# A change to a kernel

A Trainium2 kernel in Tile for eight cores. Each change is traced through the code before it is run; then its result is given, and at the end why.

## The reference

~~~python
import numpy as np
import jax
import jax.numpy as jnp
def _softmax(x, axis=-1):
    return jax.nn.softmax(x, axis=axis)
def _gelu(x):
    return jax.nn.gelu(x, approximate=True)
def _silu(x):
    return jax.nn.silu(x)
def _sigmoid(x):
    return jax.nn.sigmoid(x)
def _layernorm(x, axis=-1, eps=1e-05):
    m = jnp.mean(x, axis=axis, keepdims=True)
    v = jnp.var(x, axis=axis, keepdims=True)
    return (x - m) / jnp.sqrt(v + eps)
def _scatter_add(tgt, idx, src, axis=0):
    return tgt.at[idx].add(src)
def _segment_sum(src, seg, n):
    return jax.ops.segment_sum(src, seg, n)
kernel_name = 'mk_adj_resnorm_d2_adj_r2_0a1044'
def setup_float32(seed: int=0):
    np.random.seed(seed)
    _w = jnp.asarray
    def _rec_inputs():
        import jax
        import jax.numpy as jnp
        _gk = jax.random.key(0)
        x = -0.000125 + 0.9999 * jax.random.normal(jax.random.fold_in(_gk, 1), (128, 128, 128), jnp.float32)
        _w = (1.0 + jnp.arange(128, dtype=jnp.float32)) ** (-0.5)
        _w = _w / _w.mean()
        _pij = jnp.clip(0.03125 * _w[:, None] * _w[None, :], 0.0, 1.0)
        _a = jax.random.uniform(jax.random.fold_in(_gk, 2), (128, 128)) < _pij
        _a = jnp.logical_or(_a, jnp.swapaxes(_a, -1, -2))
        _a = jnp.logical_or(_a, jnp.eye(128, dtype=bool))
        _af = _a.astype(jnp.float32)
        _af = _af * jax.random.uniform(jax.random.fold_in(_gk, 3), (128, 128), jnp.float32, 0.05, 0.000488281)
        adj = _af
        return (x, adj)
    x, adj = _rec_inputs()
    def _L0_gnn_setup():
        import jax, jax.numpy as jnp
        import numpy as np
        B, T, D, H = (64, 1024, 128, 128)
        MAX_SKIP = 4
        def _lstm_last(Wih, Whh, bih, bhh, xs):
            N, _, Hd = xs.shape
            bias = bih + bhh
            def step(carry, x_t):
                h, c = carry
                g = x_t @ Wih.T + h @ Whh.T + bias
                i, f, gg, o = jnp.split(g, 4, axis=-1)
                c = jax.nn.sigmoid(f) * c + jax.nn.sigmoid(i) * jnp.tanh(gg)
                h = jax.nn.sigmoid(o) * jnp.tanh(c)
                return ((h, c), None)
            init = (jnp.zeros((N, Hd), xs.dtype), jnp.zeros((N, Hd), xs.dtype))
            (h_last, _), _ = jax.lax.scan(step, init, jnp.swapaxes(xs, 0, 1))
            return h_last
        key = jax.random.key(0)
        ks = jax.random.split(key, 8)
        s = 0.05
        x = jax.random.normal(ks[0], (B, T, D), jnp.float32)
        adj = jax.random.uniform(ks[1], (T, T), jnp.float32) / T
        Wg0 = jax.random.normal(ks[2], (D, H), jnp.float32) * s
        bg0 = jnp.zeros((H,), jnp.float32)
        Wg1 = jax.random.normal(ks[3], (H, H), jnp.float32) * s
        bg1 = jnp.zeros((H,), jnp.float32)
        Wih = jax.random.normal(ks[4], (MAX_SKIP, 4 * H, H), jnp.float32) * s
        Whh = jax.random.normal(ks[5], (MAX_SKIP, 4 * H, H), jnp.float32) * s
        bih = jax.random.normal(ks[6], (MAX_SKIP, 4 * H), jnp.float32) * s
        bhh = jax.random.normal(ks[7], (MAX_SKIP, 4 * H), jnp.float32) * s
        return dict(x=x, adj=adj, Wg0=Wg0, bg0=bg0, Wg1=Wg1, bg1=bg1, Wih=Wih, Whh=Whh, bih=bih, bhh=bhh)
    _L0_gnn_all = _L0_gnn_setup()
    _L0_gnn_in = {k: v for k, v in _L0_gnn_all.items() if k in ('Wg0', 'bg0', 'Wg1', 'bg1', 'Wih', 'Whh', 'bih', 'bhh')}
    del _L0_gnn_all
    def _L1_gnn_setup():
        import jax, jax.numpy as jnp
        import numpy as np
        B, J, F_IN, F_OUT = (8192, 17, 128, 128)
        key = jax.random.key(0)
        k1, k2, k3, k4 = jax.random.split(key, 4)
        gain = 1.414
        bound = gain * np.sqrt(6.0 / (F_IN + F_OUT))
        W = jax.random.uniform(k2, (3, F_IN, F_OUT), dtype=jnp.float32, minval=-bound, maxval=bound)
        stdv = 1.0 / np.sqrt(F_OUT)
        bias = jax.random.uniform(k4, (F_OUT,), dtype=jnp.float32, minval=-stdv, maxval=stdv)
        return {'x': jax.random.normal(k1, (B, J, F_IN), dtype=jnp.float32), 'W': W, 'adj': jax.random.uniform(k3, (J, J), dtype=jnp.float32), 'bias': bias}
    _L1_gnn_all = _L1_gnn_setup()
    _L1_gnn_in = {k: v for k, v in _L1_gnn_all.items() if k in ('W', 'bias')}
    del _L1_gnn_all
    return {'x': x, 'adj': adj, 'L0_gnn_Wg0': _L0_gnn_in['Wg0'], 'L0_gnn_bg0': _L0_gnn_in['bg0'], 'L0_gnn_Wg1': _L0_gnn_in['Wg1'], 'L0_gnn_bg1': _L0_gnn_in['bg1'], 'L0_gnn_Wih': _L0_gnn_in['Wih'], 'L0_gnn_Whh': _L0_gnn_in['Whh'], 'L0_gnn_bih': _L0_gnn_in['bih'], 'L0_gnn_bhh': _L0_gnn_in['bhh'], 'L1_gnn_W': _L1_gnn_in['W'], 'L1_gnn_bias': _L1_gnn_in['bias']}
def reference_float32(x, adj, L0_gnn_Wg0, L0_gnn_bg0, L0_gnn_Wg1, L0_gnn_bg1, L0_gnn_Wih, L0_gnn_Whh, L0_gnn_bih, L0_gnn_bhh, L1_gnn_W, L1_gnn_bias):
    import jax
    import jax.numpy as jnp
    def _L0_gnn_ref(x, adj, Wg0, bg0, Wg1, bg1, Wih, Whh, bih, bhh):
        import jax, jax.numpy as jnp
        import numpy as np
        B, T, D, H = (64, 1024, 128, 128)
        MAX_SKIP = 4
        def _lstm_last(Wih, Whh, bih, bhh, xs):
            N, _, Hd = xs.shape
            bias = bih + bhh
            def step(carry, x_t):
                h, c = carry
                g = x_t @ Wih.T + h @ Whh.T + bias
                i, f, gg, o = jnp.split(g, 4, axis=-1)
                c = jax.nn.sigmoid(f) * c + jax.nn.sigmoid(i) * jnp.tanh(gg)
                h = jax.nn.sigmoid(o) * jnp.tanh(c)
                return ((h, c), None)
            init = (jnp.zeros((N, Hd), xs.dtype), jnp.zeros((N, Hd), xs.dtype))
            (h_last, _), _ = jax.lax.scan(step, init, jnp.swapaxes(xs, 0, 1))
            return h_last
        h = jax.nn.relu(jnp.einsum('ts,bsh->bth', adj, x @ Wg0 + bg0))
        h = jax.nn.relu(jnp.einsum('ts,bsh->bth', adj, h @ Wg1 + bg1))
        Bv, Tv, Hd = h.shape
        for p in range(1, MAX_SKIP + 1):
            nw = Tv // p
            wins = h[:, :nw * p, :].reshape(Bv * nw, p, Hd)
            last = _lstm_last(Wih[p - 1], Whh[p - 1], bih[p - 1], bhh[p - 1], wins)
            idx = jnp.arange(nw) * p + (p - 1)
            h = h.at[:, idx, :].set(last.reshape(Bv, nw, Hd))
        return h
    def _L1_gnn_ref(x, W, adj, bias):
        import jax, jax.numpy as jnp
        import numpy as np
        B, J, F_IN, F_OUT = (8192, 17, 128, 128)
        adj_0 = jnp.diag(jnp.diagonal(adj))
        adj_1 = jnp.triu(adj, k=1)
        adj_2 = jnp.tril(adj, k=-1)
        h = jnp.einsum('bjf,kfo->kbjo', x, W)
        out = jnp.einsum('ij,bjo->bio', adj_0, h[0]) + jnp.einsum('ij,bjo->bio', adj_1, h[1]) + jnp.einsum('ij,bjo->bio', adj_2, h[2])
        return out + bias[None, None, :]
    x = _layernorm(x + _L0_gnn_ref(x, adj, L0_gnn_Wg0, L0_gnn_bg0, L0_gnn_Wg1, L0_gnn_bg1, L0_gnn_Wih, L0_gnn_Whh, L0_gnn_bih, L0_gnn_bhh), axis=-1)
    x = _layernorm(x + _L1_gnn_ref(x, L1_gnn_W, adj, L1_gnn_bias), axis=-1)
    return x
_drawn_inputs = setup_float32
def setup_float32(seed=0):
    import zlib
    import numpy as np
    out = dict(_drawn_inputs(seed))
    spreads = {'L0_gnn_bg0': (0.0, 0.8), 'L0_gnn_bg1': (0.0, 0.8)}
    factors = {'L0_gnn_Wg0': 8.0,
     'L0_gnn_Wg1': 8.0,
     'L0_gnn_Wih': 8.0,
     'L0_gnn_Whh': 8.0,
     'L0_gnn_bih': 2.76,
     'L0_gnn_bhh': 2.811}
    for name, (base, spread) in spreads.items():
        noise = np.random.default_rng([zlib.crc32(name.encode()), seed]).standard_normal(out[name].shape)
        drawn = base * np.exp(spread * noise) if base else spread * noise
        out[name] = jnp.asarray(drawn.astype(out[name].dtype))
    for name, factor in factors.items():
        out[name] = (out[name] * factor).astype(out[name].dtype)
    return out
def setup_inputs():
    return {k: jnp.asarray(v).astype(jnp.bfloat16) for k, v in setup_float32(0).items()}
def reference(**inputs):
    out = reference_float32(**{k: v.astype(jnp.float32) for k, v in inputs.items()})
    return jax.tree.map(lambda v: v.astype(jnp.bfloat16), out)
~~~

## The kernel

This version passes the check below. Parts that the changes do not touch are left out, as marked.

~~~python
from contextlib import ExitStack
import concourse.bass as bass
import concourse.tile as tile
from concourse import mybir
from concourse.libnrt import (
    TRN2_NUM_CORES_PER_NODE,
    PhysicalAddress,
    get_dma_mask_from_physical,
    logical_to_physical_core_id,
)
from concourse.kernels.custom_comms.operand import DstId, remote_transfer
from concourse.masks import make_identity
BF = mybir.dt.bfloat16
F32 = mybir.dt.float32
ALU = mybir.AluOpType
ACT = mybir.ActivationFunctionType
P = 128
NB = 16
HB = 4
# ... lines 20 to 25 stand in the diff
LAT = {PE: 0.20, AC: 0.14, DV: 0.13, PO: 0.14, SP: 0.0, DM: 1.3}
class Bank:
    def __init__(self, kind="bank"):
        self.kind = kind
        self.readers = 0
        self.idx = None
        self.done = []
class Op:
    def __init__(self, impl, deps, alloc, free, off, name, at):
        self.impl, self.deps, self.alloc, self.free, self.off, self.name, self.at = impl, deps, alloc, free, off, name, at
        self.succ = []
        self.bl = 0.0
        self.end = None
        self.start = 0.0
        self.eng = None
class Sched:
# ... lines 42 to 48 stand in the diff
        for d in deps:
            d.succ.append(o)
        for b in free:
# ... lines 52 to 93 stand in the diff
                b.idx = min((v, i) for i, v in enumerate(banks[b.kind]) if v is not None)[1]
                banks[b.kind][b.idx] = None
            for b in o.free:
                b.done.append(o.end + LAT[e])
                if len(b.done) == b.readers:
                    banks[b.kind][b.idx] = max(b.done)
# ... lines 100 to 105 stand in the diff
        assert len(order) == len(self.ops)
        order.sort(key=lambda o: o.start)
        return order
    @staticmethod
    def fill(order, fn):
        res, work, busy = [], [], 0.0
        for o in order:
            if o.eng == PE:
                while o.start - busy > 0.13:
                    d = 0.11 * (2.0 if busy < COLD else 1.0)
                    if busy >= COLD:
                        used = sum(max(0.0, e - max(s, busy - 3.4)) for s, e in work)
                        if used > FILL * 3.4:
                            busy += 0.05
                            continue
                    x = Op({PE: (d, fn)}, (), (), (), 0.0, "fill", 0.0)
                    x.eng, x.start, x.end = PE, busy, busy + d
                    res.append(x)
                    work.append((x.start, x.end))
                    busy += d
                busy = max(busy, o.end)
                work.append((o.start, o.end))
# ... lines 128 to 134 stand in the diff
    return 1.04e-3 * cols + 0.066
def dvb(cols):
    return 0.52e-3 * cols + 0.068
def pol(cols):
    return 1.75e-3 * cols + 0.1
def input_shard_spec():
    return {"x": (("core_a", "core_b", "hbm"), None, None)}
def kernel(tc, ins, outs):
    nc = tc.nc
    out = outs[0]
    NH = NB // HB
    NP = NB // 2
    S = Sched({"bank": 7, "big": 40, "S": 12, "sm": 16})
    V, G, A_, T = nc.vector, nc.gpsimd, nc.scalar, nc.tensor
    with ExitStack() as es:
        cst = es.enter_context(tc.tile_pool(name="cst", bufs=1))
        pp = es.enter_context(tc.tile_pool(name="pp", bufs=1, space=bass.MemoryType.PSUM))
        psum = [pp.tile([P, 512], F32, name=f"bank{i}") for i in range(8)]
        def pb(b, *shape, dt=F32):
            ap = psum[b.idx][:]
            if dt != F32:
                ap = ap.bitcast(dt)
            n = 1
            for v in shape:
                n *= v
            ap = ap[:, 0:n]
            if len(shape) == 2:
                ap = ap.rearrange("p (a b) -> p a b", b=shape[1])
            return ap
        def ct(shape, name, dt=BF):
            return cst.tile(shape, dt, name=name)
        work = {k: [ct([P, n], f"{k}{i}") for i in range(S.pools[k])] for k, n in (("big", 512), ("S", 768), ("sm", 256))}
        every = [ct([P, 8, 2 * P], f"every{h}") for h in range(NP)]
        adj_sb = ct([P, P], "adj_sb")
        x_sb = [ct([P, HB, P], f"x{h}") for h in range(NH)]
        wg0, wg1 = ct([P, P], "wg0"), ct([P, P], "wg1")
        bg0, bg1 = ct([P, P], "bg0"), ct([P, P], "bg1")
        brow = ct([P, 4, P], "brow")
        w1, b1 = ct([P, 3, P], "w1"), ct([1, P], "b1")
        V.memset(bg0[:], 0.0)
        G.memset(brow[:], 0.0)
        wst = {}
        ld = {}
        clock = [1.3]
        def load(eng, key, dst, src, dur):
            eng.dma_start(out=dst, in_=src)
            clock[0] += dur
            ld[key] = S.add({SP: (0.0, None)}, at=clock[0] + 1.0, name=f"ld{key}")
        def xsrc(h):
            return ins["x"][h * HB:(h + 1) * HB].rearrange("b t f -> t b f")
        def wload(eng, nm, p):
            t = ct([P, 4, P], f"st{nm}{p}")
            load(eng, (nm, p), t[:], ins["L0_gnn_" + nm][p].rearrange("(g r) f -> r g f", r=P), 0.73)
# ... lines 188 to 190 left out
        load(nc.sync, "wg0", wg0[:], ins["L0_gnn_Wg0"][:, :], 0.19)
        load(nc.scalar, "bg0", bg0[0:2, :], ins["L0_gnn_bg0"][:].partition_broadcast(2), 0.01)
        load(nc.sync, ("x", 1), x_sb[1][:], xsrc(1), 0.73)
        load(nc.scalar, "wg1", wg1[:], ins["L0_gnn_Wg1"][:, :], 0.19)
        load(nc.scalar, "bg1", bg1[:], ins["L0_gnn_bg1"][:].partition_broadcast(P), 0.19)
        wload(nc.sync, "Wih", 0)
        for j, nm in enumerate(("bih", "bhh")):
            load(nc.sync, nm, brow[4 * j:4 * j + 4], ins["L0_gnn_" + nm].rearrange("p (g r) -> g p r", r=P), 0.03)
        load(nc.sync, ("x", 2), x_sb[2][:], xsrc(2), 0.73)
        wload(nc.sync, "Wih", 1)
        wload(nc.sync, "Whh", 1)
        load(nc.sync, ("x", 3), x_sb[3][:], xsrc(3), 0.73)
        for p in (2, 3):
            wload(nc.sync, "Wih", p)
            wload(nc.sync, "Whh", p)
        load(nc.sync, "w1", w1[:], ins["L1_gnn_W"].rearrange("k f o -> f k o"), 0.55)
        load(nc.sync, "b1", b1[:], ins["L1_gnn_bias"][:].unsqueeze(0), 0.01)
        warm = ct([P, 512], "warm")
        V.memset(warm[:], 0.0)
        wa = ct([P, 1], "wa")
        A_.activation(wa[:], warm[:, 0:1], ACT.Sigmoid)
# ... lines 212 to 216 left out
        V.memset(ones[:], 1.0)
        cc = es.enter_context(tc.collective(
            replica_groups=[list(range(8))], shared_outs=[e[:] for e in every], sems=NP))
        def simple(eng, dur, fn, deps=(), **kw):
            return S.add({eng: (dur, fn)}, deps, **kw)
        def evac(cols, fa, fd, deps, bank, dd=None, name="evac"):
            return S.add({AC: (act(cols), fa), DV: (dvp(cols) if dd is None else dd, fd)}, deps, free=[bank], name=name)
        b = Bank()
        adjT = ct([P, P], "adjT")
        o = simple(PE, 0.11, lambda b=b: T.transpose(pb(b, P, dt=BF), adj_sb[:], ident[:]), [ld["adj"]], alloc=[b],
                   name="adjT", at=2.1)
        o_adjT = evac(P, lambda b=b: A_.copy(adjT[:], pb(b, P, dt=BF)), lambda b=b: V.tensor_copy(adjT[:], pb(b, P, dt=BF)),
                      [o], b, 0.14)
        rs = ct([P, HB, P], "rs")
# ... lines 231 to 233 left out
        o = simple(PE, 0.1, lambda b=b: T.matmul(pb(b, P)[0:2], lhsT=ones[:, 0:2], rhs=adjT[:], start=True, stop=True),
                   [o_adjT], alloc=[b], name="rs")
        o = simple(DV, 0.2, lambda b=b: V.tensor_copy(rhi[:], pb(b, P)[0:2]), [o], name="rhi")
        o_rs = simple(DV, 0.66, lambda b=b: V.scalar_tensor_tensor(
            out=rs[0:2], in0=rhi[:].unsqueeze(1).to_broadcast([2, HB, P]), scalar=negp[:, 0:1],
            in1=pb(b, P)[0:2].unsqueeze(1).to_broadcast([2, HB, P]), op0=ALU.mult, op1=ALU.add),
            [o], free=[b], name="rs2")
        sel = ct([P, 4], "sel")
        oh = ct([P, 4, 256], "oh")
        biasT = ct([P, 4, 4], "biasT", F32)
        o_sel = simple(PO, 0.15, lambda: G.tensor_add(sel[:], ident[:, 0:4], ident[:, 4:8]), at=2.5, name="sel")
        o_oh = None
        for k, gate in enumerate((1, 0, 3, 2)):
            o_oh = simple(PO, 0.4, lambda k=k, gate=gate: G.tensor_copy(
                oh[:, k, :], sel[:, gate:gate + 1].to_broadcast([P, 256])), [o_sel, o_oh], name="oh")
        b = Bank()
        def f(b=b):
            for p in range(4):
                T.matmul(pb(b, 4, 4)[:, p, :], lhsT=brow[:, p, :], rhs=sel[:], start=True, stop=True)
        pbias = Bank()
        def f(b=pbias):
            v = pb(b, 4, 4)
            for p in range(4):
                T.matmul(v[:, p, :], lhsT=brow[:, p, :], rhs=sel[:], start=True, stop=True)
        o = simple(PE, 0.1, f, [o_sel, ld["bih"], ld["bhh"]], alloc=[pbias], name="biasT")
        o_bias = simple(DV, 0.1, lambda: V.tensor_copy(biasT[:], pb(pbias, 4, 4)), [o], free=[pbias], name="biasT")
        wT, o_w = {}, {}
        for (nm, p), t in wst.items():
            wt = ct([P, 4, P], f"T{nm}{p}")
            b = Bank()
            def f(b=b, t=t):
                v = pb(b, 4, P, dt=BF)
                for g in range(4):
                    T.transpose(v[:, g, :], t[:, g, :], ident[:])
            o = simple(PE, mm(4, P), f, [ld[nm, p]], alloc=[b], at=2.1, name=f"tr{nm}{p}")
            o_w[nm, p] = evac(512, lambda b=b, wt=wt: A_.copy(wt[:], pb(b, 4, P, dt=BF)),
                              lambda b=b, wt=wt: V.tensor_copy(wt[:], pb(b, 4, P, dt=BF)), [o], b, 0.335, name=f"ev{nm}{p}")
            wT[nm, p] = wt
        xc = [ct([P, HB, P], f"xc{h}") for h in range(NH)]
        o_xc = []
        for h in range(NH):
            src, prev, w = x_sb[h], ld["x", h], P
            while w > 1:
                w //= 2
                dst = ct([P, HB, w], f"sx{h}_{w}", F32)
                prev = simple(PO, 0.18 + 1.75e-3 * HB * w, lambda src=src, dst=dst, w=w: G.tensor_add(
                    dst[:], src[:, :, 0:w], src[:, :, w:2 * w]), [prev], name="sx")
                src = dst
            mx = ct([P, HB], f"mx{h}", F32)
            prev = simple(PO, 0.2, lambda src=src, mx=mx: G.tensor_scalar(
                out=mx[:], in0=src[:, :, 0], scalar1=1.0 / P, scalar2=None, op0=ALU.mult), [prev], name="mx")
            o_xc.append(simple(PO, 1.0, lambda h=h, mx=mx: G.tensor_sub(
                xc[h][:], x_sb[h][:], mx[:].unsqueeze(2).to_broadcast([P, HB, P])), [prev], name="xc"))
# ... lines 287 to 297 left out
        o_late = [simple(PO, 0.05, lambda: G.memset(mhalf[:], -0.5), at=2.5)]
        o_late.append(simple(PO, 0.5, lambda: G.tensor_scalar(out=cen[:], in0=ident[:], scalar1=-1.0 / P, scalar2=None,
                                                              op0=ALU.add), at=2.5))
        o = simple(PO, 0.35, lambda: G.memset(ez[:], 0.0), at=2.5)
        for j in range(2):
            o = simple(PO, 0.18, lambda j=j: G.tensor_copy(ez[:, j, 64:128],
                                                           ident[:].rearrange("p (m j) -> p j m", j=2)[:, j, :]), [o])
        o_late.append(o)
        o_ar = []
        for k, (op, sg_) in enumerate(((ALU.is_equal, 1), (ALU.is_gt, 1), (ALU.is_gt, -1))):
            o = simple(PO, 0.24, lambda k=k, op=op, sg_=sg_: G.affine_select(
                out=am[:, k, :], in_=adjT[:], pattern=[[-sg_, P]], compare_op=op, fill=0.0, base=0,
                channel_multiplier=sg_), [o_adjT])
            o_ar.append(simple(PO, 0.24, lambda k=k: G.tensor_copy(
                ar[:, k], am[:, k, :].rearrange("p (m j) -> p j m", j=2)), [o]))
        ws, wm = ct([P, 3], "ws", F32), ct([P, 3], "wm", F32)
        bs, bm = ct([1, 1], "bs", F32), ct([1, 1], "bm", F32)
        o = simple(DV, 0.47, lambda: V.reduce_sum(ws[:], w1[:], axis=mybir.AxisListType.X), [ld["w1"]])
        o = simple(DV, 0.07, lambda: V.tensor_scalar_mul(wm[:], ws[:], 1.0 / P), [o])
        o_late.append(simple(PO, 0.8, lambda: G.tensor_sub(wc[:], w1[:], wm[:].unsqueeze(2).to_broadcast([P, 3, P])), [o]))
        o = simple(DV, 0.2, lambda: V.reduce_sum(bs[:], b1[:], axis=mybir.AxisListType.X), [ld["b1"]])
        o = simple(DV, 0.07, lambda: V.tensor_scalar_mul(bm[:], bs[:], 1.0 / P), [o])
        o_late.append(simple(DV, 0.3, lambda: V.tensor_scalar(
# ... lines 321 to 357 stand in the diff
        def cell(g, p, xin, o_x, hprev, o_h, cprev, o_c, hout, n, nb, hfree=None, halloc=()):
            first = hprev is None
            at_, oa = {}, {}
            for gate in ((0, 2, 3) if first else (1, 0, 2, 3)):
                bk = Bank()
                t = Work("big")
                def f1(bk=bk, gate=gate):
                    T.matmul(pb(bk, 512)[:, 0:n], lhsT=wT["Wih", p][:, gate, :], rhs=xin, start=True, stop=first)
                def f2(bk=bk, gate=gate):
                    T.matmul(pb(bk, 512)[:, 0:n], lhsT=wT["Whh", p][:, gate, :], rhs=hprev(), start=False, stop=True)
                def f3(bk=bk, gate=gate, t=t):
                    A_.activation(t()[:, 0:n], pb(bk, 512)[:, 0:n], ACT.Tanh if gate == 2 else ACT.Sigmoid,
                                  bias=biasT[:, p, gate:gate + 1])
                o = simple(PE, mm(1, n), f1, [o_w["Wih", p]] + o_x, alloc=[bk], name=f"x{p}")
                if not first:
                    o = simple(PE, mm(1, n), f2, [o, o_w["Whh", p], o_h], free=[hfree], name=f"h{p}")
                oa[gate] = simple(AC, act(n, ptr=True), f3, [o, o_bias], alloc=[t], free=[bk], name=f"a{p}{gate}")
                at_[gate] = t
            c, th = Work("big"), Work("big")
            if first:
                oc = simple(DV, dvb(n), lambda: V.tensor_mul(c()[:, 0:n], at_[0]()[:, 0:n], at_[2]()[:, 0:n]),
                            [oa[0], oa[2]], alloc=[c], free=[at_[0], at_[2]], name="c")
            else:
                u, v = Work("big"), Work("big")
                ou = simple(PO, pol(n), lambda: G.tensor_mul(u()[:, 0:n], at_[1]()[:, 0:n], cprev()[:, 0:n]),
                            [oa[1], o_c], alloc=[u], free=[at_[1], cprev], name="u")
                ov = simple(DV, dvb(n), lambda: V.tensor_mul(v()[:, 0:n], at_[0]()[:, 0:n], at_[2]()[:, 0:n]),
                            [oa[0], oa[2]], alloc=[v], free=[at_[0], at_[2]], name="v")
                oc = simple(DV, dvb(n), lambda: V.tensor_add(c()[:, 0:n], u()[:, 0:n], v()[:, 0:n]), [ou, ov], alloc=[c],
                            free=[u, v], name="c")
            ot = simple(AC, act(n, ps=False), lambda: A_.activation(th()[:, 0:n], c()[:, 0:n], ACT.Tanh), [oc], alloc=[th],
                        free=[c], name="th")
            oh_ = simple(DV, dvb(n), lambda: V.tensor_mul(
                hout(), at_[3]()[:, 0:n].rearrange("p (b w) -> p b w", b=nb),
                th()[:, 0:n].rearrange("p (b w) -> p b w", b=nb)), [ot, oa[3]], alloc=halloc, free=[at_[3], th], name="h")
            return c, oc, oh_
        def cellm(hh, p, xin, o_x, hprev, o_h, cg, o_c, hout, nw, hfree, halloc):
            n = HB * nw
            first = hprev is None
            s0 = 1 if first else 0
            split = 4 if 4 * n <= 512 else 3 if 3 * n <= 512 else 2
            bks = [Bank()] if split == 4 else [Bank(), Bank()]
            order = [(k, gate) for k, gate in enumerate((1, 0, 3, 2)) if k >= s0]
            def gv(lo, hi):
# ... lines 402 to 419 stand in the diff
            ga = [cg] if first else []
            def sv(lo, hi):
                return s_()[:, lo * n:hi * n].rearrange("p (k n) -> p k n", n=n)
            def cv(t):
                return t()[:, 0:2 * n].rearrange("p (k n) -> p k n", n=n)
            def sig(lo, hi, **kw):
                return simple(AC, act((hi - lo) * n), lambda: A_.activation(sv(lo, hi), gv(lo, hi), ACT.Sigmoid), [o],
                              free=[bks[0 if hi <= split else 1]], name=f"S{p}", **kw)
            if split == 2:
                o1 = sig(s0, 2, alloc=[s_])
# ... lines 430 to 439 stand in the diff
                            alloc=[cn], free=[s_, cg], name="c")
            else:
                o3 = simple(DV, dvb(2 * n), lambda: V.tensor_mul(cv(uv), sv(0, 2), cv(cg)), [o1, o2, o_c],
                            alloc=[uv], free=[s_, cg], name="uv")
                oc = simple(DV, dvb(n), lambda: V.tensor_add(cv(cn)[:, 0, :], cv(uv)[:, 0, :], cv(uv)[:, 1, :]), [o3],
                            alloc=[cn], free=[uv], name="c")
            ot = simple(AC, act(n, ps=False), lambda: A_.activation(th()[:, 0:n], cv(cn)[:, 0, :], ACT.Tanh), [oc],
                        alloc=[th], free=[cn], name="th")
            oh_ = simple(DV, dvb(n), lambda: V.tensor_mul(
                hout(), s_()[:, 2 * n:3 * n].rearrange("p (b w) -> p b w", b=HB),
                th()[:, 0:n].rearrange("p (b w) -> p b w", b=HB)), [ot, o1b], alloc=halloc, free=[s_, th], name="h")
# ... lines 451 to 457 stand in the diff
            nw = P // s
            win = H[g][:, HB * (hh % 2):HB * (hh % 2 + 1), 0:nw * s].rearrange("p b (w s) -> p b w s", s=s)
            hp, oh_, oc = None, None, None
            cg = Work("big")
            hw = None
            for k in range(s):
                if k == s - 1:
                    ho = lambda k=k: win[:, :, :, k]
                    ht = None
                else:
                    ht = Work("sm")
                    ho = lambda ht=ht: ht()[:, 0:HB * nw].rearrange("p (b w) -> p b w", b=HB)
                cg, oc, oh_ = cellm(hh, p, win[:, :, :, k], [o], hp, oh_, cg, oc, ho, nw, hw, [ht] if ht else [])
                hp, hw = ho, ht
            return oh_
        def rstd(bk, dep, nm):
# ... lines 474 to 476 left out
            for b in range(2):
                def fd(b=b):
                    V.bn_stats(out=stt[:, b, :], in_=pb(bk, 2, P)[:, b, :])
                    V.bn_aggr(out=mv[:, b, :], in_=stt[:, b, :])
                def fa(b=b):
                    A_.activation(junk[:, b, :], pb(bk, 2, P)[:, b, :], ACT.Square, scale=float(P) ** -0.5,
                                  accum_out=mv[:, b, 1:2])
                os_.append(S.add({DV: (0.34, fd), AC: (0.25, fa)}, [dep], name="bn"))
            o = simple(DV, 0.07, lambda: V.tensor_scalar(out=ve[:], in0=mv[:, :, 1], scalar1=EPS, scalar2=None, op0=ALU.add),
                       os_, name="ve")
            return r, simple(PO, 0.67, lambda: G.tensor_tensor(out=r[:], in0=ve[:], in1=mhalf[:], op=ALU.pow),
                             [o, o_late[0]], name="pow")
        def scaled(dst, bk, r, deps, nm):
            def fd():
                V.tensor_mul(dst[:], pb(bk, 2, P), r[:].unsqueeze(2).to_broadcast([P, 2, P]))
            def fa():
                for b in range(2):
                    A_.activation(dst[:, b, :], pb(bk, 2, P)[:, b, :], ACT.Copy, scale=r[:, b:b + 1])
            return S.add({DV: (dvp(256), fd), AC: (0.5, fa)}, deps, free=[bk], name=nm)
        junk = ct([P, 2, P], "junk")
        def fin(pi, o_h):
            hh, a = divmod(pi, 2)
            g, h = divmod(hh, 2)
            bs_ = 2 * a
            bk = Bank()
            def f1():
                T.matmul(pb(bk, 256), lhsT=ident[:], rhs=xc[hh][:, bs_:bs_ + 2, :].rearrange("p b f -> p (b f)"),
                         start=True, stop=False, skip_group_check=True)
                for b in range(2):
                    T.matmul(pb(bk, 2, P)[:, b, :], lhsT=H[g][:, h * HB + bs_ + b, :], rhs=cen[:], start=False,
                             stop=(b == 1), skip_group_check=True)
            o = simple(PE, mm(1, 256) + mm(2, 128), f1, [o_h, o_xc[hh]] + o_late[:2], alloc=[bk], name="F1")
            r, o2 = rstd(bk, o, f"a{pi}")
            x1 = ct([P, 2, P], f"xn{pi}")
            o_x1 = scaled(x1, bk, r, [o, o2], "x1")
            q = ct([P, 6, 2, 64], f"q{pi}")
            oq = []
            for b in range(2):
                bq = Bank()
                o = simple(PE, mm(1, 384), lambda b=b, bq=bq: T.matmul(
                    pb(bq, 384), lhsT=x1[:, b, :], rhs=ar[:].rearrange("p k j m -> p (k j m)"), start=True, stop=True),
                    [o_x1] + o_ar, alloc=[bq], name="Q")
                oq.append(evac(384, lambda b=b, bq=bq: A_.copy(q[:, :, b, :], pb(bq, 6, 64)),
                               lambda b=b, bq=bq: V.tensor_copy(q[:, :, b, :], pb(bq, 6, 64)), [o], bq, name="qe"))
            bo = Bank()
            def f2():
                T.matmul(pb(bo, 256), lhsT=one0[:], rhs=b1r[:].rearrange("p j o -> p (j o)"), start=True, stop=False,
                         skip_group_check=True)
                for j in range(2):
                    v = pb(bo, 2, P)[:, j, :]
                    T.matmul(v, lhsT=ez[:, j, 64:192], rhs=x1[:, 0, :], start=False, stop=False, skip_group_check=True)
                    T.matmul(v, lhsT=ez[:, j, 0:128], rhs=x1[:, 1, :], start=False, stop=False, skip_group_check=True)
            def f3():
                for j in range(2):
                    v = pb(bo, 2, P)[:, j, :]
                    for k in range(3):
                        T.matmul(v, lhsT=q[:, 2 * k + j, :, :].rearrange("p b m -> p (b m)"), rhs=wc[:, k, :], start=False,
                                 stop=(k == 2), skip_group_check=True)
            o = simple(PE, mm(1, 256) + mm(4, 128), f2, [o_x1] + o_late, alloc=[bo], name="R")
            o = simple(PE, mm(6, 128), f3, [o] + oq, name="O")
            r2, o2 = rstd(bo, o, f"b{pi}")
            ob = ct([P, 2, P], f"ob{pi}")
            o = scaled(ob, bo, r2, [o, o2], "ob")
            def f4():
                for arm in tc.SwitchCoreId([mybir.EngineType.Pool, mybir.EngineType.SP], n=ARMS):
# ... lines 542 to 544 left out
                    mask = get_dma_mask_from_physical(src, dst)
                    pa = PhysicalAddress.from_phys(dst)
                    cc.remote_dma_fused([remote_transfer(
                        dst_ids=[DstId(rid=arm.pa.rid, pnc=pa.pnc)], dma_engine_mask=mask,
                        remote_sem=cc.sems[pi].sem, src=ob[:].rearrange("p b f -> p (b f)"), dst=every[pi][:, rank, :])])
                    if rank == 0:
                        peers = [logical_to_physical_core_id(arm.logical + r, arm.node_id_4, trn_type="TRN2")
                                 for r in range(8)]
                        total = sum(get_dma_mask_from_physical(c, dst).bit_count() for c in peers)
                        cc.wait_inc(cc.sems[pi], total, acquire=[every[pi][:]])
                        to = out.rearrange("(r n b) (m j) f -> n (b m) r (j f)", r=8, b=2, j=2)[pi]
                        nc.sync.dma_start(out=to, in_=every[pi][:])
            o = simple(PO, 0.1, f4, [o], name="send")
# ... lines 558 to 571 stand in the diff
                fn = o.impl[o.eng][1]
                if fn is not None:
                    fn()
~~~

## The check

Each version is built for the chip and then run in the instruction-level simulator with its race detector on. The run must end, and the outputs must be finite and agree with the reference within bounds. A version can fail by a data race, a semaphore race, a deadlock, NaN or inf, wrong values, a read of memory that it has not written, or a refusal by the build. The simulator fills memory that was never written with NaN and refuses most reads of bytes that still belong to an earlier tile. Tile gives a tile its slot at its first write; tiles of one tag take their slots in the order in which the code first writes them, while other ready work may be reordered; a deadlock over slots is found when the kernel is built. The race detector takes semaphore waits and drains, with what follows from them, as order. Queue order serves between TensorE's matmuls and transposes, except in the row-tile case below; on another engine it does not order a compute instruction's write after an earlier compute instruction's read, whatever the distance. It also counts as data races, when nothing orders them, two engines on one PSUM bank and 32-partition quadrant, reads included; two matmuls from different row tiles of one tiling mode into one bank and quadrant; and two Pool instructions in which different Q7 cores both read or both write the same 16 partitions, the cores being counted from each operand's start partition. A wait on an engine's compute instruction covers its earlier compute instructions. Most reads of SBUF or PSUM bytes last written under another tensor's name are refused, padding included.

## Change 1, to the kernel above

~~~diff
--- before.py
+++ after.py
@@ -20,6 +20,9 @@
 EPS = 1e-5
 PE, AC, DV, PO, SP, DM = "PE", "ACT", "DVE", "POOL", "SP", "DMA"
 OFF = (2.4, 7.7, 4.2, -1.0)
+SOFF = {}
+PTR = {1: (2, 3), 2: (), 3: ()}
+PARTS = (2, 2, 1, 1)
 COLD = 5.0
 FILL = 0.6
 ARMS = 512
@@ -42,7 +45,7 @@
     def __init__(self, pools):
         self.ops = []
         self.pools = pools
-        self.off = 0.0
+        self.off = None
     def add(self, impl, deps=(), alloc=(), free=(), name="", at=0.0, off=None):
         deps = [d for d in deps if d is not None]
         o = Op(impl, deps, alloc, free, self.off if off is None else off, name, at)
@@ -52,42 +55,42 @@
             b.readers += 1
         self.ops.append(o)
         return o
-    def solve(self):
+    def solve(self, off):
+        for o in self.ops:
+            o.end = None
+            o.rdy = o.at
+            for b in o.alloc:
+                b.idx, b.done = None, []
         for o in reversed(self.ops):
             dur = min(v[0] for v in o.impl.values())
             o.bl = dur + max([0.15 + s.bl for s in o.succ], default=0.0)
+        for o in self.ops:
+            o.pr = o.bl + off(o.off)
         free_at = {e: 0.0 for e in (PE, AC, DV, PO, SP, DM)}
         banks = {k: [0.0] * n for k, n in self.pools.items()}
         wait = {o: len(o.deps) for o in self.ops}
         pend = [o for o in self.ops if not o.deps]
+        INF = float("inf")
         order = []
         while pend:
-            best = {}
+            avail = {k: sorted(b for b in v if b is not None) for k, v in banks.items()}
+            best, first = {}, {}
             for o in pend:
-                t0 = o.at
-                for k in {b.kind for b in o.alloc}:
-                    av = sorted(b for b in banks[k] if b is not None)
-                    need = sum(b.kind == k for b in o.alloc)
-                    t0 = max(t0, av[need - 1]) if len(av) >= need else None
-                    if t0 is None:
-                        break
-                if t0 is None:
-                    continue
-                cand = None
+                t0 = o.rdy
+                if o.alloc:
+                    av = avail[o.alloc[0].kind]
+                    if len(av) < len(o.alloc):
+                        continue
+                    t0 = max(t0, av[len(o.alloc) - 1])
+                end = INF
                 for e, (dur, _) in o.impl.items():
-                    t = max([t0, free_at[e]] + [d.end + (LAT[d.eng] if d.eng != e or e in (DV, AC, PO) else 0.0)
-                                                for d in o.deps])
-                    if cand is None or t + dur < cand[0]:
-                        cand = (t + dur, t, e)
-                _, t, e = cand
-                best.setdefault(e, []).append((t, o))
-            pick = None
-            for e, lst in best.items():
-                tmin = min(t for t, _ in lst)
-                t, o = max(((t, o) for t, o in lst if t <= tmin + 0.03), key=lambda v: v[1].bl + v[1].off)
-                if pick is None or t < pick[0]:
-                    pick = (t, e, o)
-            t, e, o = pick
+                    te = max(t0, free_at[e])
+                    if te + dur < end:
+                        end, t, e_ = te + dur, te, e
+                best.setdefault(e_, []).append((t, o))
+                first[e_] = min(first.get(e_, INF), t)
+            e = min(first, key=first.get)
+            t, o = max(((t, o) for t, o in best[e] if t <= first[e] + 0.03), key=lambda v: v[1].pr)
             o.eng, o.start, o.end = e, t, t + o.impl[e][0] * (2.0 if e == PE and t < COLD else 1.0)
             free_at[e] = o.end
             for b in o.alloc:
@@ -100,6 +103,7 @@
             pend.remove(o)
             for n in o.succ:
                 wait[n] -= 1
+                n.rdy = max(n.rdy, o.end + (0.0 if e == PE and PE in n.impl else LAT[e]))
                 if not wait[n]:
                     pend.append(n)
             order.append(o)
@@ -128,7 +132,7 @@
             res.append(o)
         return res
 def mm(n, cols):
-    return n * (0.417e-3 * cols + 0.003)
+    return n * (0.513e-3 * cols + 0.003)
 def act(cols, ps=True, ptr=False):
     return 0.833e-3 * cols + (0.05 if ps else 0.093) + (0.093 if ptr else 0)
 def dvp(cols):
@@ -321,37 +325,45 @@
             out=b1r[0:1], in0=b1[:].unsqueeze(1).to_broadcast([1, 2, P]), scalar1=bm[:, 0:1], scalar2=None,
             op0=ALU.subtract), [o]))
         H = [ct([P, 2 * HB, P], f"H{g}") for g in range(2)]
-        def gnn(hh):
+        def gnn(hh, parts):
             g, h = divmod(hh, 2)
             xs = x_sb[hh]
-            bk = [Bank() for _ in range(4)]
             xa, h1, y1 = [ct([P, HB, P], f"{n}{hh}") for n in ("xa", "h1", "y1")]
-            def f():
-                for b in range(HB):
-                    T.matmul(pb(bk[0], HB, P)[:, b, :], lhsT=xs[:, b, :], rhs=adjT[:], start=True, stop=True)
-            o = simple(PE, mm(4, P), f, [ld["x", hh], o_adjT], alloc=[bk[0]], name="xa")
-            o = evac(512, lambda: A_.copy(xa[:], pb(bk[0], HB, P)), lambda: V.tensor_copy(xa[:], pb(bk[0], HB, P)),
-                     [o], bk[0])
-            def f():
-                T.matmul(pb(bk[1], 512), lhsT=wg0[:], rhs=xa[:].rearrange("p b t -> p (b t)"), start=True, stop=False)
-                T.matmul(pb(bk[1], 512), lhsT=bg0[:], rhs=rs[:].rearrange("p b t -> p (b t)"), start=False, stop=True)
-            o = simple(PE, mm(2, 512), f, [o, o_rs, ld["wg0"], ld["bg0"]], alloc=[bk[1]], name="h1")
-            o = evac(512, lambda: A_.activation(h1[:], pb(bk[1], HB, P), ACT.Relu),
-                     lambda: V.tensor_scalar_max(h1[:], pb(bk[1], HB, P), 0.0), [o], bk[1])
-            def f():
-                for b in range(HB):
-                    T.matmul(pb(bk[2], HB, P)[:, b, :], lhsT=h1[:, b, :], rhs=wg1[:], start=True, stop=True)
-            o = simple(PE, mm(4, P), f, [o, ld["wg1"]], alloc=[bk[2]], name="y1")
-            o = simple(DV, dvp(512), lambda: V.tensor_add(y1[:], pb(bk[2], HB, P),
-                                                          bg1[:].unsqueeze(1).to_broadcast([P, HB, P])),
-                       [o, ld["bg1"]], free=[bk[2]], name="y1")
-            def f():
-                for b in range(HB):
-                    T.matmul(pb(bk[3], HB, P)[:, b, :], lhsT=y1[:, b, :], rhs=adjT[:], start=True, stop=True)
-            o = simple(PE, mm(4, P), f, [o], alloc=[bk[3]], name="H")
-            hd = H[g][:, h * HB:(h + 1) * HB, :]
-            return evac(512, lambda: A_.activation(hd, pb(bk[3], HB, P), ACT.Relu),
-                        lambda: V.tensor_scalar_max(hd, pb(bk[3], HB, P), 0.0), [o], bk[3])
+            nb = HB // parts
+            n = nb * P
+            res = []
+            def v2(t, c):
+                return t[:, c * nb:(c + 1) * nb, :]
+            for c in range(parts):
+                bk = [Bank() for _ in range(4)]
+                bb = range(c * nb, (c + 1) * nb)
+                def f(bk=bk, bb=bb):
+                    for i, b in enumerate(bb):
+                        T.matmul(pb(bk[0], nb, P)[:, i, :], lhsT=xs[:, b, :], rhs=adjT[:], start=True, stop=True)
+                o = simple(PE, mm(nb, P), f, [ld["x", hh], o_adjT], alloc=[bk[0]], name="xa")
+                o = evac(n, lambda bk=bk, c=c: A_.copy(v2(xa, c), pb(bk[0], nb, P)),
+                         lambda bk=bk, c=c: V.tensor_copy(v2(xa, c), pb(bk[0], nb, P)), [o], bk[0])
+                def f(bk=bk, c=c):
+                    T.matmul(pb(bk[1], nb, P), lhsT=wg0[:], rhs=v2(xa, c), start=True, stop=False)
+                    T.matmul(pb(bk[1], nb, P), lhsT=bg0[:], rhs=v2(rs, c), start=False, stop=True)
+                o = simple(PE, mm(2, n), f, [o, o_rs, ld["wg0"], ld["bg0"]], alloc=[bk[1]], name="h1")
+                o = evac(n, lambda bk=bk, c=c: A_.activation(v2(h1, c), pb(bk[1], nb, P), ACT.Relu),
+                         lambda bk=bk, c=c: V.tensor_scalar_max(v2(h1, c), pb(bk[1], nb, P), 0.0), [o], bk[1])
+                def f(bk=bk, bb=bb):
+                    for i, b in enumerate(bb):
+                        T.matmul(pb(bk[2], nb, P)[:, i, :], lhsT=h1[:, b, :], rhs=wg1[:], start=True, stop=True)
+                o = simple(PE, mm(nb, P), f, [o, ld["wg1"]], alloc=[bk[2]], name="y1")
+                o = simple(DV, dvp(n), lambda bk=bk, c=c: V.tensor_add(
+                    v2(y1, c), pb(bk[2], nb, P), bg1[:].unsqueeze(1).to_broadcast([P, nb, P])),
+                    [o, ld["bg1"]], free=[bk[2]], name="y1")
+                def f(bk=bk, bb=bb):
+                    for i, b in enumerate(bb):
+                        T.matmul(pb(bk[3], nb, P)[:, i, :], lhsT=y1[:, b, :], rhs=adjT[:], start=True, stop=True)
+                o = simple(PE, mm(nb, P), f, [o], alloc=[bk[3]], name="H")
+                hd = H[g][:, h * HB + c * nb:h * HB + (c + 1) * nb, :]
+                res.append(evac(n, lambda bk=bk, hd=hd: A_.activation(hd, pb(bk[3], nb, P), ACT.Relu),
+                                lambda bk=bk, hd=hd: V.tensor_scalar_max(hd, pb(bk[3], nb, P), 0.0), [o], bk[3]))
+            return res
         class Work(Bank):
             def __call__(self):
                 return work[self.kind][self.idx]
@@ -402,18 +414,25 @@
                 b, o = (0, 0) if hi <= split else (1, split)
                 return pb(bks[b], 512)[:, (lo - o) * n:(hi - o) * n].rearrange("p (k n) -> p k n", n=n)
             def f1():
+                opened = set()
+                def opens(k):
+                    b = 0 if k < split else 1
+                    new = b not in opened
+                    opened.add(b)
+                    return new
                 for lo, hi in ((s0, split), (split, 4)):
+                    hi = min([hi] + [k for k in PTR[p] if k >= lo])
                     if lo < hi:
-                        T.matmul(gv(lo, hi), lhsT=brow[:, p, :], rhs=oh[:, lo:hi, 0:n], start=True, stop=False,
+                        T.matmul(gv(lo, hi), lhsT=brow[:, p, :], rhs=oh[:, lo:hi, 0:n], start=opens(lo), stop=False,
                                  skip_group_check=True)
                 for k, gate in order:
-                    T.matmul(gv(k, k + 1)[:, 0, :], lhsT=wT["Wih", p][:, gate, :], rhs=xin, start=False, stop=first,
+                    T.matmul(gv(k, k + 1)[:, 0, :], lhsT=wT["Wih", p][:, gate, :], rhs=xin, start=opens(k), stop=first,
                              skip_group_check=True)
             def f2():
                 for k, gate in order:
                     T.matmul(gv(k, k + 1)[:, 0, :], lhsT=wT["Whh", p][:, gate, :], rhs=hprev(), start=False, stop=True,
                              skip_group_check=True)
-            o = simple(PE, 2 * mm(len(order), n), f1, [o_w["Wih", p], o_oh] + o_x, alloc=bks, name=f"X{p}")
+            o = simple(PE, mm(2 * len(order) - len(PTR[p]), n), f1, [o_w["Wih", p], o_oh] + o_x, alloc=bks, name=f"X{p}")
             if not first:
                 o = simple(PE, mm(4, n), f2, [o, o_w["Whh", p], o_h], free=[hfree], name=f"H{p}")
             s_, cn, th, uv = Work("S"), Work("big"), Work("sm"), Work("big")
@@ -430,10 +449,14 @@
                 o1b = None
             else:
                 o1 = o1b = sig(s0, 3, alloc=[s_])
-            o2 = simple(AC, act(n), lambda: A_.activation(cv(cg)[:, 1, :], gv(3, 4)[:, 0, :], ACT.Tanh), [o], alloc=ga,
+            def kw(k):
+                return {"bias": biasT[:, p, (1, 0, 3, 2)[k]:(1, 0, 3, 2)[k] + 1]} if k in PTR[p] else {}
+            o2 = simple(AC, act(n, ptr=3 in PTR[p]), lambda: A_.activation(cv(cg)[:, 1, :], gv(3, 4)[:, 0, :], ACT.Tanh,
+                                                                           **kw(3)), [o, o_bias], alloc=ga,
                         free=[bks[-1]], name=f"g{p}")
             if split == 2:
-                o1b = S.add({AC: (act(n), lambda: A_.activation(sv(2, 3), gv(2, 3), ACT.Sigmoid))}, [o, o1],
+                o1b = S.add({AC: (act(n, ptr=2 in PTR[p]), lambda: A_.activation(
+                    sv(2, 3)[:, 0, :], gv(2, 3)[:, 0, :], ACT.Sigmoid, **kw(2)))}, [o, o1, o_bias],
                             free=[bks[1]], name=f"S{p}")
             if first:
                 oc = simple(DV, dvb(n), lambda: V.tensor_mul(cv(cn)[:, 0, :], sv(1, 2)[:, 0, :], cv(cg)[:, 1, :]), [o1, o2],
@@ -451,7 +474,7 @@
             return cn, oc, oh_
         def lstm1(hh, o):
             hs = H[hh // 2][:, HB * (hh % 2):HB * (hh % 2 + 1), :]
-            return cell(hh, 0, hs, [o], None, None, None, None, lambda: hs, 512, HB)[2]
+            return cell(hh, 0, hs, o, None, None, None, None, lambda: hs, 512, HB)[2]
         def lstm(hh, p, o):
             g = hh // 2
             s = p + 1
@@ -558,14 +581,19 @@
             o = simple(DM, 0.25, None, [o], name="bc")
             return simple(DM, 1.6, None, [o], name="st")
         for hh in range(4):
-            S.off = OFF[hh]
-            o = lstm1(hh, gnn(hh))
+            def off(stage, d=0.0):
+                S.off = (hh, stage, d)
+            off(0)
+            o = gnn(hh, PARTS[hh])
+            off(1)
+            o = lstm1(hh, o)
             for p in (1, 2, 3):
+                off(p + 1)
                 o = lstm(hh, p, o)
             for a in range(2):
-                S.off = OFF[hh] - 0.5 * a
+                off(5, -0.5 * a)
                 fin(2 * hh + a, o)
-        order = S.fill(S.solve(), lambda: T.matmul(psum[7][:, 0:256], lhsT=warm[:, 0:P], rhs=warm[:, 0:256], start=True,
+        order = S.fill(S.solve(lambda k: 0.0 if k is None else OFF[k[0]] + SOFF.get(k[:2], 0.0) + k[2]), lambda: T.matmul(psum[7][:, 0:256], lhsT=warm[:, 0:P], rhs=warm[:, 0:256], start=True,
                                                    stop=True))
         with tc.manual_schedule():
             for o in order:
~~~

### Trace

1. The hunks in order.
 - Constants: adds `SOFF = {}`, `PTR`, `PARTS`.
 - `Sched.__init__`: `self.off` becomes `None`, a key instead of a number.
 - `solve(off)`: resets per-op and per-bank state, computes `o.pr`, keeps an incremental `o.rdy`, and looks for slots in `o.alloc[0].kind` only.
 - `mm`: a cost constant.
 - `gnn(hh, parts)`: splits the four batches into parts, with four banks per part, and returns a list.
 - `cellm` `f1`: `start` comes from `opens(k)`; the bias matmul is cut at gates in `PTR[p]`.
 - `o2`, `o1b`: take `biasT` as activation bias.
 - `lstm1`: passes `o` as a list.
 - Main loop: `S.off = (hh, stage, d)`, and `solve` receives a lambda.
 No tile, pool, semaphore or DMA is added.

2. `solve`, state. `o.rdy = o.at` is set for every op, and `n.rdy = max(n.rdy, o.end + ...)` runs for each successor before `wait[n]` reaches zero. Does an op enter `pend` with an incomplete `rdy`? No: it is appended only when the last dependency has been processed. A duplicate dependency is counted both in `len(o.deps)` and in `succ`, so the counts agree. `b.readers` is set in `add` and is not reset, while `b.done` is cleared; `len(b.done) == b.readers` still fires once per bank.

3. `solve`, kinds. `av = avail[o.alloc[0].kind]` would be wrong for an op taking two kinds. Printed allocations: `[b]`, `[pbias]`, `[bk]`, `[bk[0]]` to `[bk[3]]`, `bks`, `[t]`, `[c]`, `[u]`, `[v]`, `[th]`, `[s_]`, `[cn]`, `[uv]`, `ga` (`cg`, "big"), `[ht]`, `[bo]`, `[bq]`. Each is of one kind. `t0` takes the second smallest time for two banks, and the later loop takes the two smallest entries, so a start is never before a slot's last release.

4. `solve`, order. Could a consumer sort before its producer? `order.sort(key=lambda o: o.start)` is by start. A PE consumer starts no earlier than the producer's end, and every op with a function has a positive duration; others add `LAT`. A bank's next owner starts at or after `max(b.done)`, which is past each reader's end. So code is emitted producer first and readers before the next writer. Tile then builds the semaphores from that emission.

5. Does `pend` ever have ops with no slot, so that `min(first, ...)` raises? The risky holder is `X`, which takes one or two of 7 banks and waits for `H`. For p=2 the three steps' `X` ops become ready together. Step 0 has the larger `bl`, since its chain runs through step 1's `H`; all three have the same `t`, key offset and bank need, so step 0 goes first, then step 1. A held step-1 bank therefore waits on step-0 work that already has its banks and needs only "S", "big", "sm" slots: 12, 40 and 16 for four chains. In `fin`, `R` holds `bo` until `O`, which needs the two `Q` evacuations; the `Q` ops have the longer tail, so they outrank `R` from the same `o_x1`. The `gnn` parts hold one bank at a time. No cycle of holders appears, though this rests on priorities and not on a hard bound.

6. Offset keys. Ops before the loop have `off` `None`, giving 0.0. In the loop `(hh, stage, d)` gives `OFF[k[0]] + SOFF.get(k[:2], 0.0) + k[2]`, with `SOFF` empty. `off` is called at once, so late binding of `hh` does not matter.

7. `gnn`, hh=0, parts=2: `nb` 2, `n` 256; c=0 covers batches 0 and 1, c=1 covers 2 and 3. For hh=2, parts=1: `nb` 4, `n` 512, as before. Are closures late-bound? `bk`, `bb`, `c` and `hd` are default arguments; `nb`, `xs`, `xa`, `h1`, `y1` belong to the call. In `xa`, i=0 and i=1 both use `start=True` in one bank; the second clears bits, not data, and nothing accumulates there later. The `h1` pair covers the same 256 columns, start then add. `v2(rs, c)` reads a subset of what was read before; the lines filling `rs` outside rows 0:2 are left out. The parts write disjoint slices of `H[g]`, at h*4+c*nb.

8. `lstm1` gives `cell` the list `[evac0, evac1]`, used as `[o_w["Wih", p]] + o_x`, so the read of all 512 columns follows both parts. `cell` returns a single `oh_`, and `lstm` still wraps it as `[o]`.

9. `f1`, p=1: s=2, nw=64, n=256, split=2, two banks. First step, s0=1: (1,2) gives hi=2, bias on bank 0 columns 256..511 with `opens(1)` True; (2,4) gives hi=min(4,2,3)=2, skipped. Then k=1 False, k=2 opens bank 1 True at columns 0..255, k=3 False at columns 256..511. Does k=3 add onto old data? The Trainium skill (PSUM) says the first matmul's flag clears the bits of the whole 2 KiB bank in the quadrants written, here all four; k=3 thus finds clear bits and overwrites. Second step, s0=0: (0,2) opens bank 0 with bias over both gates, k=0 and 1 accumulate, k=2 opens bank 1, k=3 overwrites; `f2` then adds to all four. A single opening per bank means no later clear breaks an open sum.

10. p=2: n=168, split=3; empty `PTR` leaves hi unchanged; (s0,3) opens bank 0 (504 columns), (3,4) opens bank 1. p=3: n=128, split=4; (s0,4) opens the only bank, (4,4) is skipped, and `opens` sees k<4 as bank 0. As before.

11. Bias. For p=1, k=2 is gate 3 and k=3 is gate 2; `kw` indexes `(1, 0, 3, 2)[k]`, matching `order`. `biasT[r, p, g]` is the sum over j of `brow[4j+g, p, r]` through `sel`, so bih+bhh. It is fp32 `[P, 1]`, legal for ScalarE as a pointer bias, and `cell` uses it already. Neither gate gets the bias twice, since the `brow` matmul skipped them; gates 0 and 1 get it only there. `o_bias` is a dependency of both activations. Inside `sig` the parameter `kw` shadows the function harmlessly. The operands `sv(2,3)[:,0,:]` and `gv(2,3)[:,0,:]` are both `[128, 256]`. Bank 1 is released by `o2` and `o1b`, two readers, both ScalarE.

12. Weighing. Pool operands keep their start partitions, `cc` sends are unchanged, and every core gets the same order. The riskiest access is k=3 of p=1 accumulating into columns that no matmul of its own opened; `start=opens(k)` at k=2, clearing the whole bank, closes it. The residual risk is slot exhaustion in the greedy scheduler. The version is expected to pass.

Verdict before the run: it passes the check (chance of passing: 90 in 100).

### Result

The version passed the check.

## Why change 1 passed

A near version gave wrong values:

~~~text
AssertionError: relative error 9.971302e-02 > 2e-2
assert 0.09971302170858214 < 0.02
~~~

From that version to this one:

~~~diff
--- before.py
+++ after.py
@@ -415,11 +415,17 @@
                 return pb(bks[b], 512)[:, (lo - o) * n:(hi - o) * n].rearrange("p (k n) -> p k n", n=n)
             def f1():
+                opened = set()
+                def opens(k):
+                    b = 0 if k < split else 1
+                    new = b not in opened
+                    opened.add(b)
+                    return new
                 for lo, hi in ((s0, split), (split, 4)):
                     hi = min([hi] + [k for k in PTR[p] if k >= lo])
                     if lo < hi:
-                        T.matmul(gv(lo, hi), lhsT=brow[:, p, :], rhs=oh[:, lo:hi, 0:n], start=True, stop=False,
+                        T.matmul(gv(lo, hi), lhsT=brow[:, p, :], rhs=oh[:, lo:hi, 0:n], start=opens(lo), stop=False,
                                  skip_group_check=True)
                 for k, gate in order:
-                    T.matmul(gv(k, k + 1)[:, 0, :], lhsT=wT["Wih", p][:, gate, :], rhs=xin, start=k in PTR[p], stop=first,
+                    T.matmul(gv(k, k + 1)[:, 0, :], lhsT=wT["Wih", p][:, gate, :], rhs=xin, start=opens(k), stop=first,
                              skip_group_check=True)
             def f2():
~~~

The place that could break is p=1 in `cellm`. With n=256 and split 2, gates k=2 and k=3 share bank 1, and `PTR[1] = (2, 3)` removes the bias matmul that used to open that bank. `start=opens(k)` keeps it right: k=2 opens bank 1, k=3 gets False. The Trainium skill's PSUM page says a first matmul clears the written bits, not the data, of the whole 2 KiB bank on the quadrants written, and a later unflagged matmul overwrites where the bit is clear. So k=3 overwrites columns 256 to 511, and the four `Whh` matmuls of `f2` then add to `Wih` sums.

The near version had `start=k in PTR[p]`, True for both. k=3's start cleared the bits over k=2's columns 0 to 255. In the second step of p=1, `f2` for k=2 (gate 3, the output gate) then found clear bits and replaced the `Wih` term instead of adding. The first step runs no `f2`, so it was unharmed. The values stay finite, as in `relative error 9.971302e-02 > 2e-2`. The message names no gate, but only the `start` flags differ in what runs: for p=2 and p=3 `PTR` is empty, and there both versions give the same flags.

On a chip. No chip run of this version is shown, and a pass in the simulator leaves that open.

The trace in hindsight. Step 9 decided it: one opening per bank, with k=3 finding clear bits. It did not spell out the loss in `f2` that a second start causes, which the near version's run shows. Step 3's "Each is of one kind" covers printed allocations only, and step 7 notes that `rs`'s fill is left out. Step 5 rested on priorities, "not on a hard bound"; the pass settles that the greedy scheduler did not run out of slots here. Step 2 has one order wrong: in the printed code `wait[n] -= 1` comes before the update of `n.rdy`, so for the last dependency `wait[n]` is already zero when `n.rdy` is set. The update still comes before `if not wait[n]` and the append to `pend`, so the conclusion of step 2 holds.

To carry over. When a matmul that opened a PSUM bank is removed, check that a start is still issued first in that bank and quadrant, and that no other start comes there while later matmuls will still add to a sum in that bank.
